# A change to a kernel

A Trainium2 kernel in raw Bass. Each change is traced through the code before it is run; then its result is given, and at the end why.

## The inputs

From the reference program:

~~~python
kernel_name = 'mk_flamingo_gated_d1_seqx_r4_2e12b6'
~~~

The reference program's inputs, by name, type and shape:

~~~text
x: float32 [2, 512, 256]
ctx_1024: float32 [2, 1024, 256]
mask_BxSxS2_bk1: bool [2, 512, 1024]
g_xattn: float32 [1]
g_ffn: float32 [1]
L0_xattn_Wq: float32 [256, 1024]
L0_xattn_Wk: float32 [256, 1024]
L0_xattn_Wv: float32 [256, 1024]
L0_xattn_Wo: float32 [1024, 256]
L0_xattn_bo: float32 [256]
L0_ffn_Wg: float32 [256, 8]
L0_ffn_bg: float32 [8]
L0_ffn_W1: float32 [8, 256, 256]
L0_ffn_b1: float32 [8, 256]
L0_ffn_W2: float32 [8, 256, 256]
L0_ffn_b2: float32 [8, 256]
~~~

## The kernel

This version passes the check below. Parts that the changes do not touch are left out, as marked.

~~~python
from contextlib import ExitStack
import math
import concourse.bass as bass
from concourse import mybir
ALU = mybir.AluOpType
ACT = mybir.ActivationFunctionType
AX = mybir.AxisListType
F32 = mybir.dt.float32
BF16 = mybir.dt.bfloat16
I32 = mybir.dt.int32
U8 = mybir.dt.uint8
U16 = mybir.dt.uint16
P = 128
# ... lines 14 to 22 left out
        self.v_ps = sem(f"v_ps_{kind}")
        self.v_act = sem(f"v_act_{kind}")
        self.v_dve = sem(f"v_dve_{kind}")
# ... lines 26 to 58 left out
        self.earlier = part("earlier", [P, qt, e])
# ... lines 60 to 65 left out
def flamingo_kernel(nc, x, ctx_in, mask, g_xattn, g_ffn, wq, wk, wv, wo, bo, wg, bg, w1, b1, w2, b2, out):
    B, N, D = x.shape
    S = ctx_in.shape[1]
    INNER = wq.shape[1]
    DH = 64
    H = INNER // DH
    E, _, I = w1.shape
# ... lines 73 to 75 left out
    DC = D // P
    IC = I // P
    QT = N // P
    TT = B * QT
    T = B * N
    CK = 256
    KT = CK // P
    NC = S // CK
    KB = 32
    NB = S // KB
    WB = 5
    WK = WB * KB
    M = INNER // P
    PER = 2 * M
    KU = M // 2
# ... lines 91 to 93 left out
    CH = T // P
# ... lines 95 to 100 left out
    with ExitStack() as stack:
        def sb(name, shape, dt=F32):
            return stack.enter_context(nc.sbuf_tensor(name, shape, dt))
        def sem(name):
            return stack.enter_context(nc.semaphore(name))
        wq_sb = sb("wq_sb", [P, DC, INNER])
        wk_sb = sb("wk_sb", [P, DC, INNER])
# ... lines 108 to 119 left out
        ident = sb("ident", [P, P])
        ones = sb("ones", [P, P])
        before = sb("before", [P, P])
# ... lines 123 to 127 left out
        empty_row = sb("empty_row", [P, RW])
        stats = sb("stats", [P, TT, 6])
# ... lines 130 to 135 stand in the diff
        rowmin = sb("rowmin", [P, TT, NB])
        fullrow = sb("fullrow", [P, TT])
# ... lines 138 to 156 left out
        ctxT = sb("ctxT", [P, DC, CK])
        k_sb = sb("k_sb", [P, M, CK])
        v_sb = sb("v_sb", [P, KT, INNER])
# ... lines 160 to 162 left out
        xn = pT[:].rearrange("p a h k n -> p (a h k n)").rearrange("p (t d) -> p t d", d=D)
# ... lines 164 to 193 left out
        over_any = sb("over_any", [1, 1], I32)
# ... lines 195 to 202 left out
        o_bank = stack.enter_context(nc.psum_tensor("o_bank", [P, 2, 512], F32))
        bank = [pair[:, i] for pair in (s_bank[0], s_bank[1], t_bank, o_bank) for i in range(2)]
        s_x = [None] + [sem(f"s_x{b}") for b in range(1, B)]
# ... lines 206 to 208 left out
        s_wk = [sem(f"s_wk{u}") for u in range(1, KU + 1)]
        s_early_ctx = sem("s_early_ctx")
        early_ctxT_ps = sem("early_ctxT_ps")
        early_ctxT = sem("early_ctxT")
# ... lines 213 to 216 left out
        ident_ready = sem("ident_ready")
# ... lines 218 to 223 left out
        ln_ready = sem("ln_ready")
# ... lines 225 to 235 left out
        first = Visit(sem, "first")
# ... lines 237 to 259 left out
        place_ready = sem("place_ready")
        table_ready = sem("table_ready")
        s_empty = sem("s_empty")
# ... lines 263 to 269 left out
        over_listed = sem("over_listed")
        experts = [Experts(sem, name, loads) for name, loads in (("first", 1), ("second", E), ("over", 1))]
# ... lines 272 to 278 stand in the diff
        V_ORDER = (0, 2, 3, 1)
        def xt2_bank(tt):
# ... lines 281 to 288 left out
        JOBS = M
# ... lines 290 to 311 left out
        def wk_cols(u):
            return slice((u - 1) * 2 * P, u * 2 * P)
        def early_k_bank(u):
            return bank[6 if u == KU else u]
        def early_k_dst(u):
            return k_sb[:, 2 * u - 2:2 * u, 0:WK], early_k_bank(u).rearrange("p (m k) -> p m k", m=2)[:, :, 0:WK]
        def window_v_dst(v):
# ... lines 319 to 326 stand in the diff
        @block.sync
        def _(sp):
            def load_x(b):
                sp.dma_start(x_sb[:, b * QT:(b + 1) * QT, :],
                             x[b].rearrange("(q p) d -> p q d", p=P)).then_inc(s_x[b], 16)
# ... lines 332 to 334 left out
            def load_wq(half):
                cols = slice(half * INNER // 2, (half + 1) * INNER // 2)
# ... lines 337 to 345 stand in the diff
            for b in range(1, B):
                load_mask(b)
# ... lines 348 to 355 left out
            def load_first_ctx():
                sp.wait_ge(visits_listed, 1)
                sp.wait_ge(early_ctxT_ps, 1)
                for b in range(B):
                    load_ctx(b, b, sp.value_load(visit[0:1, b, 1:2], min_val=0, max_val=NC - 1)).then_inc(s_first_ctx[b], 16)
# ... lines 361 to 385 left out
            def rest(later_too):
# ... lines 387 to 393 left out
                if later_too:
                    sp.wait_ge(first.k_ps, KU)
                else:
                    sp.wait_ge(first.v_ps, 1)
                for k in range(CH):
                    sp.dma_start(chunk_rows[:, :, k, :], empty_row[:].unsqueeze(1).broadcast_to([P, E, RW]))\
                        .then_inc(s_empty, 16)
# ... lines 401 to 413 left out
                sp.wait_ge(s_sorted, 16 * TT)
# ... lines 415 to 443 left out
        def _(pool):
            nc.gpsimd.memset(ident[:], 0.0).then_inc(pool_step, 1)
            nc.gpsimd.memset(eps[:], EPS).then_inc(ident_ready, 1)
            nc.gpsimd.memset(ones[:], 1.0).then_inc(ident_ready, 1)
            for e in range(E):
                nc.gpsimd.memset(first_w[:, e:e + 1], float(E - e)).then_inc(ident_ready, 1)
            pool.wait_ge(pool_step, 1)
            nc.gpsimd.affine_select(out=ident[:], in_=ident[:], compare_op=ALU.not_equal, fill=1.0, base=0,
                                    pattern=[[-1, P]], channel_multiplier=1).then_inc(ident_ready, 1)
# ... lines 453 to 471 left out
            nc.gpsimd.affine_select(out=before[:], in_=before[:], compare_op=ALU.is_gt, fill=0.0, base=0,
# ... lines 473 to 479 stand in the diff
                nc.gpsimd.tensor_scalar(bo_sb[:], bo_sb[:], gate[:, 0:1], None, ALU.mult).then_inc(pool_step, 1)
                pool.wait_ge(pool_step, 3)
                nc.gpsimd.tensor_tensor(x_sb, x_sb, bo_sb[:].unsqueeze(1).broadcast_to([P, TT, D]),
                                        ALU.add).then_inc(xb_ready, 1)
# ... lines 484 to 486 left out
            def scatter(tt):
                nc.gpsimd.indirect_dma_start(out=sorted_rows, in_=rows[:, tt, :], in_offset=None,
                                             out_offset=bass.IndirectOffsetOnAxis(
                                                 ap=routes[tt // QT].place[:, tt % QT:tt % QT + 1], axis=0))\
                    .then_inc(s_sorted, 16)
# ... lines 492 to 496 left out
            def put_out(g, p):
                pool.wait_ge(experts[g].y_taken, p + 1)
                nc.gpsimd.indirect_dma_start(out=out_rows, in_=srow[g][:, p, 0:D], in_offset=None,
                                             out_offset=bass.IndirectOffsetOnAxis(
                                                 ap=srow[g][:, p, TOKEN:RW].bitcast(I32), axis=0),
                                             bounds_check=T - 1, oob_is_err=False).then_inc(s_out, 16)
            def normalise(S, g, keys, also):
                for u in range(PER):
# ... lines 505 to 507 left out
                    nc.gpsimd.tensor_tensor(part, part, r_col[:, u % PB].rearrange("p i h -> p (i h)")
                                            .unsqueeze(2).broadcast_to([P, 4, keys]), ALU.mult).then_inc(S.pn_ready, 1)
                    also(u)
            def normalise_window(b, also):
                for u in range(PER):
                    job, a = u // 2, u % 2
                    r = r_col[:, u % PB]
                    pool.wait_ge(first.r_col_ready, b * PER + (u + 1))
                    nc.gpsimd.tensor_tensor(window_wide(u), window_wide(u), r.rearrange("p i h -> p (i h)")
                                            .unsqueeze(2).broadcast_to([P, 4, WIDE]), ALU.mult).then_inc(first.pn_ready, 1)
                    nc.gpsimd.tensor_tensor(left_probs[:, job % 2, :, a * DH:(a + 1) * DH]
                                            .rearrange("p i (h k) -> p i h k", h=2), window_left(u),
                                            r.unsqueeze(3).broadcast_to([P, 2, 2, LEFT]), ALU.mult).then_inc(first.pn_ready, 1)
                    also(u)
            def sort_first_batch(u, first_scatter=1):
                if u == first_scatter:
                    pool.wait_ge(s_empty, 16 * CH)
                    pool.wait_ge(place_ready, 1)
                    for q in range(2):
# ... lines 527 to 532 stand in the diff
                pool.reg_mov(left, pool.value_load(visit[0:1, b, 0:1], min_val=1, max_val=NC))
                pool.reg_add(left, left, -1)
                with pool.Fori(0, NC - 1):
                    with pool.If(pool.snap(left) > 0):
                        normalise(later, pool.snap(done) * PER, CK, nothing)
# ... lines 538 to 541 left out
            def rest(later_too):
                if later_too:
                    pool.wait_ge(visits_listed, 1)
                for b in range(B):
# ... lines 546 to 552 stand in the diff
                        add_bo()
                        pool.wait_ge(s_b2, 16)
                        nc.gpsimd.tensor_scalar(b2_sb[:], b2_sb[:], gate[:, 1:2], None, ALU.mult).then_inc(b2_ready, 1)
                for e in range(E):
                    add_b2(0, e, e)
                pool.wait_ge(place_ready, 2)
                for q in range(QT):
# ... lines 560 to 569 stand in the diff
                        with pool.If(used > k):
                            pool.reg_mov(chunk_expert, pool.value_load(over_code[0:1, k:k + 1], min_val=0, max_val=E - 1))
                            e = pool.snap(chunk_expert, min_val=0, max_val=E - 1)
                            pool.wait_ge(experts[2].sxn_ready, k + 1)
                            nc.gpsimd.tensor_tensor(srow[2][:, k, 0:D], srow[2][:, k, 0:D],
                                                    b2_sb[:, bass.ds(e, 1), :].rearrange("p e d -> p (e d)"), ALU.add)\
# ... lines 576 to 589 left out
        def _(act):
            act.dma_start(ctx_sb[:, 0, 0, :], ctx_in[0, LAST * KB:LAST * KB + WIDE, :]).then_inc(s_early_ctx, 16)
            act.dma_start(ctx_sb[0:LEFT, 0, 1, :], ctx_in[0, LAST * KB + WIDE:S, :]).then_inc(s_early_ctx, 16)
            for u in range(1, 3):
                act.dma_start(wk_sb[:, :, wk_cols(u)], wk.rearrange("(c p) n -> p c n", p=P)[:, :, wk_cols(u)])\
                    .then_inc(s_wk[u - 1], 16)
            act.wait_ge(ident_ready, E + 3)
# ... lines 597 to 606 left out
            def take_xt2(tt):
                act.wait_ge(xt2_ps, tt + 1)
                nc.scalar.copy(xnT[:, :, tt * P:(tt + 1) * P],
                               xt2_bank(tt).rearrange("p (c n) -> p c n", c=DC)).then_inc(xt2_sb, 1)
# ... lines 611 to 626 stand in the diff
            act.dma_start(bo_sb[:], bo.unsqueeze(0).broadcast_to([P, D])).then_inc(s_small, 16)
            act.dma_start(bg_sb[:], bg.unsqueeze(0).broadcast_to([P, E])).then_inc(s_small, 16)
# ... lines 629 to 632 left out
            def take_q(b, m):
                act.wait_ge(q_ps, b * M + m + 1)
                nc.scalar.copy(q_sb[:, b, m, :], bank[m % 4]).then_inc(q_odd if m % 2 else q_even, 1)
# ... lines 636 to 645 left out
            def take_pT(S, g, u):
# ... lines 647 to 649 left out
                nc.scalar.copy(pT[:, u % 2, 0].rearrange("p t n -> p (t n)"), bank[4]).then_inc(S.pT_act, 1)
            def take_o(S, g, u, slot):
                act.wait_ge(S.o_ready, g + (u + 1))
                nc.scalar.copy(*o_dst(slot, u)).then_inc(S.o_act, 1)
            def take_ctxT(S, n):
                act.wait_ge(S.ctxT_ps, n + (2 if S is later else 1))
                nc.scalar.copy(ctxT[:].rearrange("p c k -> p (c k)"), bank[0]).then_inc(S.ctxT_ready, 1)
# ... lines 657 to 660 left out
            def window_exp(b, u):
                m, j = unit_of(u)
                for i in range(2):
                    act.wait_ge(first.negm_ready, 4 * b * PER + (4 * u + 2 * i + 2))
                    for h in range(2):
                        at = (slice(None), 2 * j + i, slice(2 * m + h, 2 * m + h + 1))
                        last = nc.scalar.activation(window_part(u, i, h), window_part(u, i, h), ACT.Exp,
                                                    bias=negm_run[at], scale=-1.0, accum_out=l_run[at])
                last.then_inc(first.probs_ready, 1)
            def job_pT_wide(b, job):
                act.wait_ge(first.ptrans_ready, 3 * (b * JOBS + job) + 2)
                if job >= 1:
                    act.wait_ge(first.o_ready, b * JOBS + job)
                nc.scalar.copy(wide_pT[:, 1].rearrange("p h n -> p (h n)"), bank[5]).then_inc(first.pT_act, 1)
            def attend_window(b, fill, also):
                if b > 0:
                    for u in range(0, KU, 2):
                        act.wait_ge(first.k_ps, (b - 1) * KU + (u + 1))
                        nc.scalar.copy(*window_k_dst(u + 1)).then_inc(first.k_act, 1)
                        also(f"k{u}")
                else:
                    for u in range(2):
                        window_exp(b, u)
                act.wait_ge(first.v_ps, b * 3 + 1)
                nc.scalar.copy(*window_v_dst(0)).then_inc(first.v_act, 1)
# ... lines 686 to 696 stand in the diff
                        fill(0)
                    job_pT_wide(b, job)
                for k in range(1, 4):
                    fill(k)
            def attend(S, n, slot, sums, fill, also):
                g = n * PER
                for u in range(0, KU, 2):
                    act.wait_ge(S.k_ps, n * KU + (u + 1))
                    nc.scalar.copy(*k_dst(u + 1)).then_inc(S.k_act, 1)
                    also(f"k{u}")
                for u in range(AHEAD):
                    take_exp(S, g, u, sums)
                    act.wait_ge(S.v_ps, n * VU + (2 * u + 1))
                    nc.scalar.copy(*v_dst(V_ORDER[2 * u])).then_inc(S.v_act, 1)
# ... lines 711 to 748 left out
            def take_sxT(X, p):
# ... lines 750 to 752 left out
                nc.scalar.copy(sxT[:, p % 2, :], bank[p % 2][:, 0:D]).then_inc(X.sxT_ready, 1)
# ... lines 754 to 759 left out
                    last = nc.scalar.activation(hT[:, p % 2, at], hT_bank(p)[:, at], ACT.Gelu, bias=bias(ic))
                last.then_inc(X.hT_ready, 1)
# ... lines 762 to 768 stand in the diff
                nc.scalar.copy(xnT[:, 0, N:T], bank[4]).then_inc(pro_act, 1)
                act.wait_ge(pro_ps, 4)
                nc.scalar.copy(xnT[:, 1, N:T], bank[5]).then_inc(pro_act, 1)
                for b in range(B):
# ... lines 773 to 785 left out
                    also = no_fill if b == 0 else first_batch_xt2
# ... lines 787 to 818 left out
                with act.If(act.value_load(over_any[0:1, 0:1], min_val=0, max_val=1) > 0):
                    act.wait_ge(over_listed, 1)
                    used = act.value_load(over_used[0:1, 0:1], min_val=0, max_val=NV)
                    for k in range(NV):
                        with act.If(used > k):
# ... lines 824 to 827 left out
                            nc.scalar.copy(h_sb[:, 0, :], bank[4][:, 0:I]).then_inc(experts[2].h_ready, 1)
# ... lines 829 to 845 left out
        def _(dve):
# ... lines 847 to 852 left out
            def variance(tiles):
                for t in tiles:
                    last = nc.vector.bn_stats(stats[:, t, :], x_sb[:, t, :])
                then(last)
                for t in tiles:
                    last = nc.vector.bn_aggr(rows[:, t, MEAN:MEAN + 2], stats[:, t, :])
                last.then_inc(var_ready, 1)
            def norm(a, z, dst, ready):
                stds[0] += 1
                dve.wait_ge(std_ready, stds[0])
                then(nc.vector.reciprocal(rows[:, a:z, RSTD:RSTD + 1].rearrange("p t o -> p (t o)"), std[:, a:z]))
                for t in range(a, z):
                    nc.vector.tensor_scalar(dst[:, t, :], x_sb[:, t, :], rows[:, t, MEAN:MEAN + 1],
                                            rows[:, t, RSTD:RSTD + 1], ALU.subtract, ALU.mult).then_inc(ready, 1)
            def take_q(b, m):
                dve.wait_ge(q_ps, b * M + m + 1)
# ... lines 869 to 926 left out
            def first_norm(t):
                dve.wait_ge(first_std, t + 1)
# ... lines 929 to 934 stand in the diff
                first_norm(t - 1)
            first_norm(QT - 1)
            dve.sem_inc(var_ready, 1)
            dve.wait_ge(pro_ps, 2)
            nc.vector.tensor_copy(xnT[:, 1, 0:N], bank[5]).then_inc(pro_dve, 1)
# ... lines 940 to 951 stand in the diff
            dve.reg_mov(done, 0)
            left = dve.alloc_register("dve_left")
            def route_logits(b):
# ... lines 955 to 968 left out
            def route_earlier(b):
                R = routes[b]
                then(nc.vector.memset(R.earlier[:, 0, :], 0.0))
                for q in range(1, QT):
                    then(nc.vector.tensor_tensor(R.earlier[:, q, :], R.earlier[:, q - 1, :], R.onehot[:, q - 1, :],
                                                 ALU.add))
            def route_rank(b):
                R = routes[b]
                dve.wait_ge(rank_ps, b + 1)
                base = chunk_row if b == 0 else routes[b - 1].next_row
                nc.vector.tensor_tensor(R.rank[:], bank[5][:, 64:64 + E], base[:], ALU.add).then_inc(rank_taken, 1)
                if b == 0:
                    last = nc.vector.scalar_tensor_tensor(R.next_row[:], bank[5][:, 64 + E:64 + 2 * E], float(P), base[:],
                                                          ALU.max, ALU.add)
                else:
                    last = nc.vector.tensor_tensor(R.next_row[:], bank[5][:, 64 + E:64 + 2 * E], base[:], ALU.add)
                last.then_inc(rank_taken, 1)
                dve.wait_ge(rank_taken, 2 * b + 2)
            def route_place(b):
                R = routes[b]
                then(nc.vector.tensor_tensor(R.place_e[:], R.earlier[:], R.rank[:].unsqueeze(1).broadcast_to([P, QT, E]),
                                             ALU.add))
                then(nc.vector.tensor_tensor(R.place_e[:], R.place_e[:], R.onehot[:], ALU.mult))
                then(nc.vector.tensor_reduce(R.place_f[:], R.place_e[:], AX.X, ALU.add))
                nc.vector.tensor_copy(R.place[:], R.place_f[:]).then_inc(place_ready, 1)
            def over_test():
                then(nc.vector.tensor_tensor(over_rows[:], routes[1].next_row[0:1, :], chunk_row[0:1, :], ALU.subtract))
                then(nc.vector.tensor_reduce(over_most[:], over_rows[:], AX.X, ALU.max))
                nc.vector.tensor_scalar(over_any[:], over_most[:], 2.0 * P, None, ALU.is_gt).then_inc(over_ready, 1)
# ... lines 998 to 1016 left out
            def second_norm(tt):
                dve.wait_ge(wo_ready, tt + 1)
                nc.vector.scalar_tensor_tensor(x_sb[:, tt, :], bank[6 + tt % 2][:, 0:D], gate[:, 0:1], x_sb[:, tt, :],
                                               ALU.mult, ALU.add).then_inc(x2_ready, 1)
# ... lines 1021 to 1027 left out
            def bias_chunk(p):
                dve.wait_ge(experts[1].sxn_ready, p + 1)
                row = srow[1][:, p, 0:D]
                nc.vector.tensor_tensor(row, row, b2_sb[:, p, :], ALU.add).then_inc(experts[1].b2_added, 1)
# ... lines 1032 to 1067 left out
            def window_max(b, u):
                m, j = unit_of(u)
                if u >= PB:
                    dve.wait_ge(first.ptrans_ready, 3 * (b * JOBS + (u - PB) // 2) + 3)
                dve.wait_ge(first.scores_ready, b * PER + (u + 1))
                for i in range(2):
                    q = 2 * j + i
                    for h in range(2):
                        nc.vector.tensor_tensor_reduce(window_part(u, i, h),
                                                       s_bank[u % 2][:, h, i * CK:i * CK + WK],
                                                       maskneg[:, q, 0:WK], -SCALE, LARGEST, ALU.add, ALU.min,
                                                       negm_run[:, q, 2 * m + h:2 * m + h + 1]).then_inc(first.negm_ready, 1)
            def window_sum(b, u):
                m, j = unit_of(u)
                dve.wait_ge(first.probs_ready, b * PER + (u + 1))
                if u >= PB:
                    dve.wait_ge(first.pn_ready, 2 * (b * PER + (u - PB + 1)))
                nc.vector.reciprocal(r_col[:, u % PB], l_run[:, 2 * j:2 * j + 2, 2 * m:2 * m + 2])\
                    .then_inc(first.r_col_ready, 1)
            def job_pT_rest(b, job):
                for part, (dst, src) in enumerate(((wide_pT[:, 0].rearrange("p h n -> p (h n)"), bank[4]),
                                                   (left_pT, bank[7][:, HALF:]))):
                    dve.wait_ge(first.ptrans_ready, 3 * (b * JOBS + job) + 1 + 2 * part)
                    if job >= 1:
                        dve.wait_ge(first.o_ready, b * JOBS + job)
                    nc.vector.tensor_copy(dst, src).then_inc(first.pT_dve, 1)
            def job_o(b, job):
                quad, j = job // 2, job % 2
# ... lines 1096 to 1101 stand in the diff
                    nc.vector.tensor_scalar(maskneg[:, :, 0:WK], mask_sb[:, b * QT:(b + 1) * QT, bass.ds(w * KB, WK)],
                                            -BIG, None, ALU.mult).then_inc(first.mask_ready, 1)
                    for u in range(1, KU, 2):
                        dve.wait_ge(first.k_ps, (b - 1) * KU + (u + 1))
                        nc.vector.tensor_copy(*window_k_dst(u + 1)).then_inc(first.k_dve, 1)
                    dve.wait_ge(first.mask_ready, b)
                also("k")
                for u in range(2):
# ... lines 1110 to 1131 stand in the diff
                    if job >= 1:
                        job_o(b, job - 1)
                    if job + 1 < JOBS:
# ... lines 1135 to 1140 stand in the diff
                fill(3)
            def attend(S, n, b, slot, c, low, total, fill, also):
                g = n * PER
                nc.vector.tensor_scalar(maskneg[:], mask_sb[:, b * QT:(b + 1) * QT, bass.ds(c * CK, CK)],
                                        -BIG, None, ALU.mult).then_inc(S.mask_ready, 1)
                for u in range(1, KU, 2):
                    dve.wait_ge(S.k_ps, n * KU + (u + 1))
# ... lines 1148 to 1150 left out
                for u in range(AHEAD):
                    take_max(S, g, u, low)
                    also(f"v{u}")
                    dve.wait_ge(S.v_ps, n * VU + (2 * u + 2))
                    nc.vector.tensor_copy(*v_dst(V_ORDER[2 * u + 1])).then_inc(S.v_dve, 1)
# ... lines 1156 to 1185 left out
            def route_first_batch(where):
                if where == "k":
                    route_logits(0)
                    route_earlier(0)
                elif where == "v0":
                    route_rank(0)
                elif where == "v1":
                    route_place(0)
            def first_batch_straight(where):
                route_first_batch(where)
                if where == M - 2:
                    first_rows(range(2))
                elif where == M - 1:
                    first_rows(range(3, 6))
            def later_visits(b):
                dve.reg_mov(left, dve.value_load(visit[0:1, b, 0:1], min_val=1, max_val=NC))
                dve.reg_add(left, left, -1)
                with dve.Fori(0, NC - 1) as i:
                    with dve.If(dve.snap(left) > 0):
# ... lines 1205 to 1215 left out
                        nc.vector.tensor_tensor(w_new[:], w_new[:], lsum[:], ALU.mult).then_inc(merge_step, 1)
                        dve.wait_ge(merge_step, ks + 2)
                        nc.vector.tensor_tensor(l_run[:], w_old[:], w_new[:], ALU.add).then_inc(merge_step, 1)
# ... lines 1219 to 1222 left out
                        nc.vector.tensor_tensor(w_new[:], w_new[:], l_inv[:], ALU.mult).then_inc(merge_step, 1)
# ... lines 1224 to 1230 left out
                        dve.wait_ge(first.o_act, (b + 1) * M)
                        dve.wait_ge(first.o_dve, (b + 1) * M)
                        dve.wait_ge(later.o_act, (k + 1) * M)
                        dve.wait_ge(later.o_dve, (k + 1) * M)
                        for m in range(M):
                            if m + 1 < M:
                                if m >= 1:
                                    dve.wait_ge(merge_ps, k * M + m)
                                widen(m + 1)
                            dve.wait_ge(merge_ps, k * M + (m + 1))
# ... lines 1241 to 1243 left out
                            dve.wait_ge(merged, k * M + (m + 1))
                            last = nc.vector.tensor_tensor(oT[:, b, m, :], oT[:, b, m, :], oT[:, B, m, :], ALU.add)
# ... lines 1246 to 1248 left out
                        dve.reg_add(done, done, 1)
                        dve.reg_add(left, left, -1)
# ... lines 1251 to 1257 stand in the diff
                    if b > 0:
                        dve.wait_ge(xb_ready, 1)
# ... lines 1260 to 1277 left out
                route_earlier(1)
                route_rank(1)
                route_place(1)
                take_y(0, 1)
                take_y(0, 2)
# ... lines 1283 to 1288 stand in the diff
                        norm_chunk(1, e)
                    if 1 <= e <= E:
# ... lines 1291 to 1297 stand in the diff
                        with dve.If(used > k):
                            dve.wait_ge(experts[2].s_rows[0], 16 * (k + 1))
# ... lines 1300 to 1313 left out
        def _(pe):
            pe.sem_inc(later.ctxT_ps, 1)
            def keep_busy(count):
# ... lines 1317 to 1323 stand in the diff
                for c in range(DC):
                    last = nc.tensor.transpose(bank[4 + c][:, i * P:(i + 1) * P],
                                               xn[:, b * QT + i, c * P:(c + 1) * P], ident[:])
                    if i == QT - 1:
                        last.then_inc(pro_ps, 1)
            def early_context():
# ... lines 1330 to 1334 left out
                last.then_inc(early_ctxT_ps, 1)
            def early_keys(u):
                pe.wait_ge(s_wk[u - 1], 16)
                for i in range(2):
                    m = 2 * u - 2 + i
                    for c in range(DC):
                        last = nc.tensor.matmul(early_k_bank(u)[:, i * CK:i * CK + WK], wk_sb[:, c, m * P:(m + 1) * P],
                                                ctxT[:, c, 0:WK], start=(c == 0), stop=(c == DC - 1))
                last.then_inc(early_k_ps, 1)
            def visit_sums():
                pe.wait_ge(visit_part, B)
# ... lines 1346 to 1360 stand in the diff
            done = pe.alloc_register("pe_done")
            pe.reg_mov(done, 0)
            left = pe.alloc_register("pe_left")
            def project_tile(tt):
                b, q = tt // QT, tt % QT
                if q == 1:
                    pe.wait_ge(first.o_dve, (b + 1) * M)
# ... lines 1368 to 1398 left out
            def project_q(b, m):
                if m >= 4:
                    pe.wait_ge(q_odd if m % 2 else q_even, b * KU + m // 2 - 1)
                elif b > 0:
                    pe.wait_ge(first.negm_ready, 4 * (b * PER - 1 + m // 2))
                if b == 0 and m == 1:
                    pe.wait_ge(early_k, KU)
# ... lines 1406 to 1415 left out
            def context(S, n, b):
# ... lines 1417 to 1420 left out
                pe.wait_ge(q_even, (b + 1) * KU - 1)
# ... lines 1422 to 1426 left out
            def window_context(b):
                pe.wait_ge(s_first_ctx[b], 32)
                pe.wait_ge(q_even, (b + 1) * KU - 1)
# ... lines 1430 to 1434 left out
            def attend_window(b, fill, also):
                g = b * PER
                def scores(u):
                    m, j = unit_of(u)
                    if u >= 2:
                        pe.wait_ge(first.negm_ready, 4 * g + 4 * (u - 1))
                    for i in range(2):
                        q = 2 * j + i
                        for h in range(2):
                            last = nc.tensor.matmul(s_bank[u % 2][:, h, i * CK:i * CK + WK],
                                                    q_sb[head_rows[h], b, m, q * P:(q + 1) * P],
                                                    k_sb[head_rows[h], m, 0:WK], start=True, stop=True)
                    last.then_inc(first.scores_ready, 1)
                def transposes(job):
                    if job >= 1:
                        pe.wait_ge(first.pT_dve, b * PER + 2 * job)
                    for a in range(2):
                        u = 2 * job + a
                        pe.wait_ge(first.pn_ready, 2 * (g + u) + 1)
                        if a == 1 and job >= 1:
                            pe.wait_ge(first.pT_act, b * JOBS + job)
                        for i in range(2):
                            for h in range(2):
                                last = nc.tensor.transpose(bank[4 + a][:, h * HALF + i * P:h * HALF + (i + 1) * P],
                                                           window_wide(u)[:, 2 * i + h, :], ident[:])
                        last.then_inc(first.ptrans_ready, 1)
                    if job >= 1:
                        pe.wait_ge(first.o_dve, b * JOBS + job)
                    else:
                        pe.wait_ge(first.v_act, b * 2 + 2)
                        pe.wait_ge(first.v_dve, b * 2 + 2)
                    pe.wait_ge(first.pn_ready, 2 * (g + 2 * job + 2))
                    for i in range(2):
                        last = nc.tensor.transpose(bank[7][:, HALF + i * P:HALF + (i + 1) * P], left_probs[:, job % 2, i, :],
                                                   ident[:])
                    last.then_inc(first.ptrans_ready, 1)
                def values(job):
                    quad = job // 2
                    pe.wait_ge(first.pT_dve, b * PER + 2 * job + 2)
                    if job >= 1:
                        pe.wait_ge(first.o_dve, b * JOBS + job)
# ... lines 1476 to 1478 left out
                    for a in range(2):
                        if a == 1:
                            pe.wait_ge(first.pT_act, b * JOBS + (job + 1))
# ... lines 1482 to 1486 left out
                def project_v(v):
                    for c in range(DC):
                        if v < 2:
                            by_head = wv_sb[:, c, :].rearrange("p (m h d) -> p h m d", h=2, d=DH)
                            last = nc.tensor.matmul(window_v_dst(v)[1], ctxT[:, c, wide_keys[v]], by_head[:, v],
                                                    start=(c == 0), stop=(c == DC - 1))
                        else:
                            by_slot = wv_sb[:, c, :].rearrange("p (g s d) -> p s g d", s=4, d=DH)
                            for s in range(4):
                                last = nc.tensor.matmul(bank[7][left_rows[s], 0:256], ctxT[:, c, left_keys[s % 2]], by_slot[:, s],
                                                        start=(c == 0), stop=(c == DC - 1))
                    last.then_inc(first.v_ps, 1)
                pe.wait_ge(q_even, (b + 1) * KU)
                pe.wait_ge(q_odd, (b + 1) * KU)
                if b > 0:
                    pe.wait_ge(first.ctxT_ready, b)
                    for u in range(1, 1 + KU):
                        for i in range(2):
                            m = 2 * u - 2 + i
                            for c in range(DC):
                                last = nc.tensor.matmul(bank[u % 4][:, i * CK:i * CK + WK],
                                                        wk_sb[:, c, m * P:(m + 1) * P], ctxT[:, c, 0:WK],
                                                        start=(c == 0), stop=(c == DC - 1))
                        last.then_inc(first.k_ps, 1)
                        also(f"k{u}")
                    pe.wait_ge(x2_ready, b * QT)
                    project_v(0)
                    pe.wait_ge(first.k_act, (b - 1) * 2 + 2)
                    pe.wait_ge(first.k_dve, (b - 1) * 2 + 2)
                    scores(0)
                    scores(1)
                else:
                    scores(0)
                    scores(1)
                    pe.wait_ge(s_wv, 16)
# ... lines 1522 to 1533 stand in the diff
                        fill(0)
                    if job == 0:
                        pe.wait_ge(first.v_act, b * 2 + 1)
                    else:
                        values(job - 1)
                    if job + 1 == JOBS and b > 0:
                        fill(0)
                    transposes(job)
                fill(1)
                values(JOBS - 1)
                fill(2)
                fill(3)
            def attend(S, n, b, fill, also):
                g = n * PER
                def scores(u):
                    m, j = u // 2, u % 2
                    if u >= 2:
                        pe.wait_ge(S.negm_ready, 4 * g + 4 * (u - 1))
                    for i in range(2):
                        q = 2 * j + i
                        for h in range(2):
                            last = nc.tensor.matmul(s_bank[u % 2][:, h, i * CK:(i + 1) * CK],
                                                    q_sb[head_rows[h], b, m, q * P:(q + 1) * P],
                                                    k_sb[head_rows[h], m, :], start=True, stop=True)
                    last.then_inc(S.scores_ready, 1)
# ... lines 1559 to 1569 left out
                def values(u):
# ... lines 1571 to 1573 left out
                    if u >= 2:
                        pe.wait_ge(S.o_dve if u % 2 else S.o_act, n * M + u // 2)
# ... lines 1576 to 1581 left out
                def project_v(v):
                    t, half = v // (INNER // 512), v % (INNER // 512)
                    for c in range(DC):
                        last = nc.tensor.matmul(bank[4 + v], ctxT[:, c, t * P:(t + 1) * P],
                                                wv_sb[:, c, half * 512:(half + 1) * 512],
                                                start=(c == 0), stop=(c == DC - 1))
                    last.then_inc(S.v_ps, 1)
                pe.wait_ge(q_even, (b + 1) * KU)
                pe.wait_ge(q_odd, (b + 1) * KU)
# ... lines 1591 to 1728 left out
            def rest(later_too):
# ... lines 1730 to 1733 left out
                for b in range(B):
# ... lines 1735 to 1749 left out
                    also = no_fill if b == 0 else first_batch_logits
# ... lines 1751 to 1851 left out
~~~

## The check

Each version is built for the chip and then run in the instruction-level simulator with its race detector on. The run must end, and the outputs must be finite and agree with the reference within bounds. A version can fail by a data race, a semaphore race, a deadlock, NaN or inf, wrong values, a read of memory that it has not written, or a refusal by the build. The simulator fills memory that was never written with NaN and refuses most reads of bytes that still belong to an earlier tile.

## Change 1, to the kernel above

~~~diff
--- before.py
+++ after.py
@@ -130,6 +130,7 @@
         std = sb("std", [P, TT])
         eps = sb("eps", [P, 1])
         warm = sb("warm", [P, 1])
+        of_slot = sb("of_slot", [P, 2])
         xnT = sb("xnT", [P, DC, T])
         q_sb = sb("q_sb", [P, B, M, N])
         w1_sb = q_sb[:, 0].rearrange("p m n -> p (m n)").rearrange("p (e c i) -> p e c i", e=E, c=DC)
@@ -272,7 +273,7 @@
         b2_ready = sem("b2_ready")
         empty_ready = sem("empty_ready")
         s_out = sem("s_out")
-        left_zero = sem("left_zero")
+        slot_ready = sem("slot_ready")
         head_rows = [slice(r * DH, (r + 1) * DH) for r in range(2)]
         def hT_bank(p):
             return bank[2 + p % 2]
@@ -319,8 +320,9 @@
             return v_sb[:, 0, v * 512:(v + 1) * 512], bank[(4, 6)[v]]
         v_left = v_sb[:, 1, 0:INNER // 2].rearrange("p (g h d) -> p g h d", h=2, d=DH)
         left_rows = [slice(s * LEFT, (s + 1) * LEFT) for s in range(4)]
-        def left_v_dst(s):
-            return v_left[left_rows[s], :, s % 2, :], bank[7][left_rows[s], 0:256].rearrange("p (g d) -> p g d", d=DH)
+        V1_AT, LEFT_AT = (2, 3), (3, 2)
+        def left_v_dst(h):
+            return v_left[:, :, h, :], bank[7][:, 0:256].rearrange("p (g d) -> p g d", d=DH)
         def o_dst(slot, u):
             return oT[:, slot, u // 2, (u % 2) * CK:(u % 2 + 1) * CK], bank[6 + u % 2][:, 0:CK]
         block = stack.enter_context(nc.Block())
@@ -337,9 +339,10 @@
                 sp.dma_start(wq_sb[:, :, cols], wq.rearrange("(c p) n -> p c n", p=P)[:, :, cols]).then_inc(s_wq[half], 16)
             for q in range(QT):
                 sp.dma_start(x_sb[:, q, :], x[0, q * P:(q + 1) * P, :]).then_inc(s_x_tile[q], 16)
-            for u in range(3, KU + 1):
-                sp.dma_start(wk_sb[:, :, wk_cols(u)], wk.rearrange("(c p) n -> p c n", p=P)[:, :, wk_cols(u)])\
-                    .then_inc(s_wk[u - 1], 16)
+                if q >= 2:
+                    u = q + 1
+                    sp.dma_start(wk_sb[:, :, wk_cols(u)], wk.rearrange("(c p) n -> p c n", p=P)[:, :, wk_cols(u)])\
+                        .then_inc(s_wk[u - 1], 16)
             load_wq(0)
             load_mask(0)
             load_wq(1)
@@ -473,7 +476,6 @@
                                     pattern=[[1, P]], channel_multiplier=-1).then_inc(route_const, 1)
             nc.gpsimd.memset(empty_row[:, 0:TOKEN], 0.0).then_inc(empty_ready, 1)
             nc.gpsimd.memset(empty_row[:, TOKEN:RW].bitcast(I32), NOWHERE).then_inc(empty_ready, 1)
-            nc.gpsimd.memset(v_sb[:, 1, :], 0.0).then_inc(left_zero, 1)
             def add_bo():
                 pool.wait_ge(gate_ready, 1)
                 pool.wait_ge(ln_ready, TT)
@@ -527,6 +529,12 @@
                         scatter(q)
                 elif u in (first_scatter + 2, first_scatter + 4):
                     scatter((u - first_scatter) // 2 + 1)
+            def sort_window_batch(u):
+                if u in (3, 5, 7, 9):
+                    if u == 3:
+                        pool.wait_ge(s_empty, 16 * CH)
+                        pool.wait_ge(place_ready, 1)
+                    scatter((u - 3) // 2)
             def nothing(u):
                 pass
             def later_visits(b):
@@ -546,7 +554,7 @@
                     if later_too:
                         normalise(first, b * PER, CK, nothing if b == 0 else sort_first_batch)
                     else:
-                        normalise_window(b, nothing if b == 0 else sort_first_batch)
+                        normalise_window(b, nothing if b == 0 else sort_window_batch)
                     if later_too:
                         later_visits(b)
                     if b == 0:
@@ -560,10 +568,12 @@
                     scatter(QT + q)
                 for e in range(E):
                     put_out(0, e)
-                for e in range(E):
+                for e in range(E - 1):
                     put_out(1, e)
                 pool.wait_ge(over_ready, 1)
-                with pool.If(pool.value_load(over_any[0:1, 0:1], min_val=0, max_val=1) > 0):
+                any_over = pool.value_load(over_any[0:1, 0:1], min_val=0, max_val=1)
+                put_out(1, E - 1)
+                with pool.If(any_over > 0):
                     pool.wait_ge(over_listed, 1)
                     used = pool.value_load(over_used[0:1, 0:1], min_val=0, max_val=NV)
                     for k in range(NV):
@@ -611,16 +621,19 @@
             def take_early_k(u):
                 act.wait_ge(early_k_ps, u)
                 nc.scalar.copy(*early_k_dst(u)).then_inc(early_k, 1)
-            act.wait_ge(early_ctxT_ps, 1)
-            nc.scalar.copy(ctxT[:, :, 0:WK], bank[7].rearrange("p (c k) -> p c k", c=DC)[:, :, 0:WK]).then_inc(early_ctxT, 1)
             for t in range(QT):
                 act.wait_ge(first_var, t + 1)
                 nc.scalar.activation(std[:, t:t + 1], rows[:, t, VAR:VAR + 1], ACT.Sqrt, bias=eps[:]).then_inc(first_std, 1)
-            for u in range(1, KU):
+                if t == 1:
+                    act.wait_ge(early_ctxT_ps, 1)
+                    nc.scalar.copy(ctxT[:, :, 0:WK], bank[7].rearrange("p (c k) -> p c k", c=DC)[:, :, 0:WK])\
+                        .then_inc(early_ctxT, 1)
+            for u in range(1, 3):
                 take_early_k(u)
             act.wait_ge(pro_ps, 1)
             nc.scalar.copy(xnT[:, 0, 0:N], bank[4]).then_inc(pro_act, 1)
-            take_early_k(KU)
+            for u in range(3, KU + 1):
+                take_early_k(u)
             act.dma_start(gate_in[:, 0:1], g_xattn.unsqueeze(0).broadcast_to([P, 1])).then_inc(s_small, 16)
             act.dma_start(gate_in[:, 1:2], g_ffn.unsqueeze(0).broadcast_to([P, 1])).then_inc(s_small, 16)
             act.dma_start(b1_rows, b1).then_inc(s_b1, 16)
@@ -686,11 +699,17 @@
                 if b > 0:
                     for u in range(2):
                         window_exp(b, u)
-                act.wait_ge(first.v_ps, b * 3 + 3)
-                nc.scalar.copy(*left_v_dst(0))
-                nc.scalar.copy(*left_v_dst(1)).then_inc(first.v_act, 1)
+                if b == 0:
+                    window_exp(b, 2)
+                act.wait_ge(first.v_ps, b * 3 + LEFT_AT[b])
+                nc.scalar.activation(*left_v_dst(0), ACT.Identity, scale=of_slot[:, 0:1]).then_inc(first.v_act, 1)
+                if b > 0:
+                    window_exp(b, 2)
+                window_exp(b, 3)
                 for job in range(JOBS):
-                    if job + 1 < JOBS:
+                    if job == 0:
+                        pass
+                    elif job + 1 < JOBS:
                         for u in (2 * job + 2, 2 * job + 3):
                             window_exp(b, u)
                     else:
@@ -762,7 +781,7 @@
             def expert_bias(e):
                 return lambda ic: b1T[:, ic, e:e + 1]
             def rest(later_too):
-                act.wait_ge(left_zero, 1)
+                act.wait_ge(slot_ready, 1)
                 if later_too:
                     take_ctxT(first, 0)
                 act.wait_ge(pro_ps, 3)
@@ -929,6 +948,9 @@
                 then(nc.vector.reciprocal(rows[:, t, RSTD:RSTD + 1], std[:, t:t + 1]))
                 nc.vector.tensor_scalar(xn[:, t, :], x_sb[:, t, :], rows[:, t, MEAN:MEAN + 1], rows[:, t, RSTD:RSTD + 1],
                                         ALU.subtract, ALU.mult).then_inc(ln_ready, 1)
+            dve.wait_ge(ident_ready, E + 3)
+            nc.vector.tensor_reduce(of_slot[:], ident[:].rearrange("p (s h k) -> p h s k", s=2, h=2), AX.XY, ALU.add)\
+                .then_inc(slot_ready, 1)
             first_variance(0)
             for t in range(1, QT):
                 first_variance(t)
@@ -940,12 +962,12 @@
             any_visible(0)
             any_visible(1)
             then(nc.vector.tensor_scalar(maskneg[:, :, 0:WK], mask_sb[:, 0:QT, LAST * KB:S], -BIG, None, ALU.mult))
+            dve.wait_ge(s_x[1], 16)
+            variance(range(QT, TT))
+            norm(QT, TT, xn, ln_ready)
             find_windows()
             dve.wait_ge(b1_ps, 1)
             nc.vector.tensor_copy(b1T[:].rearrange("p c e -> p (c e)"), bank[7][:, 0:IC * E]).then_inc(b1_ready, 1)
-            dve.wait_ge(s_x[1], 16)
-            variance(range(QT, TT))
-            norm(QT, TT, xn, ln_ready)
             for m in range(5, M, 2):
                 take_q(0, m)
             done = dve.alloc_register("dve_done")
@@ -1096,6 +1118,10 @@
                 dve.wait_ge(first.o_ready, b * JOBS + job + 1)
                 nc.vector.tensor_copy(oT[:, b, 2 * quad:2 * quad + 2, j * HALF:(j + 1) * HALF],
                                       o_bank[:, :, 0:HALF]).then_inc(first.o_dve, 1)
+            def take_left_v(b):
+                dve.wait_ge(first.v_ps, b * 3 + LEFT_AT[b])
+                dst, src = left_v_dst(1)
+                nc.vector.tensor_scalar(dst, src, of_slot[:, 1:2], None, ALU.mult).then_inc(first.v_dve, 1)
             def attend_window(b, w, fill, also):
                 g = b * PER
                 if b > 0:
@@ -1110,22 +1136,23 @@
                     window_max(b, u)
                 also("v0")
                 window_sum(b, 0)
+                window_max(b, 2)
+                if b > 0:
+                    take_left_v(b)
+                window_sum(b, 1)
+                dve.wait_ge(first.v_ps, b * 3 + V1_AT[b])
+                nc.vector.tensor_copy(*window_v_dst(1)).then_inc(first.v_dve, 1)
+                window_max(b, 3)
                 if b == 0:
-                    window_sum(b, 1)
-                dve.wait_ge(first.v_ps, b * 3 + 2)
-                nc.vector.tensor_copy(*window_v_dst(1)).then_inc(first.v_dve, 1)
-                also("v1")
-                if b > 0:
-                    window_sum(b, 1)
-                dve.wait_ge(first.v_ps, b * 3 + 3)
-                nc.vector.tensor_copy(*left_v_dst(2))
-                nc.vector.tensor_copy(*left_v_dst(3)).then_inc(first.v_dve, 1)
+                    take_left_v(b)
                 for job in range(JOBS):
-                    if job + 1 < JOBS:
+                    if 1 <= job and job + 1 < JOBS:
                         window_max(b, 2 * job + 2)
                     if job >= 1:
                         window_sum(b, 2 * job + 1)
-                    if job + 1 < JOBS:
+                    if job == 0:
+                        pass
+                    elif job + 1 < JOBS:
                         window_max(b, 2 * job + 3)
                     else:
                         fill(0)
@@ -1135,6 +1162,8 @@
                         window_sum(b, 2 * job + 2)
                     job_pT_rest(b, job)
                     also(job)
+                    if job == 0:
+                        also("v1")
                 fill(1)
                 job_o(b, JOBS - 1)
                 fill(2)
@@ -1251,7 +1280,7 @@
                     with dve.Else():
                         dve.nop()
             def rest(later_too):
-                dve.wait_ge(left_zero, 1)
+                dve.wait_ge(slot_ready, 1)
                 if later_too:
                     list_visits()
                 for b in range(B):
@@ -1283,6 +1312,7 @@
                 over_test()
                 for e in range(3, E):
                     take_y(0, e)
+                any_over = dve.value_load(over_any[0:1, 0:1], min_val=0, max_val=1)
                 for e in range(E + 3):
                     if e < E:
                         dve.wait_ge(experts[1].s_rows[e], 16)
@@ -1291,7 +1321,7 @@
                         bias_chunk(e - 1)
                     if e >= 3:
                         take_y(1, e - 3)
-                with dve.If(dve.value_load(over_any[0:1, 0:1], min_val=0, max_val=1) > 0):
+                with dve.If(any_over > 0):
                     over_table()
                     used = dve.value_load(over_used[0:1, 0:1], min_val=0, max_val=NV)
                     for k in range(NV):
@@ -1317,7 +1347,7 @@
                 for _ in range(count):
                     nc.tensor.matmul(bank[0][:, 0:P], ones[:], ones[:], start=True, stop=True)
             pe.wait_ge(ident_ready, 2)
-            keep_busy(5)
+            keep_busy(7)
             pe.wait_ge(ident_ready, E + 3)
             def xn_transpose(b, i):
                 pe.wait_ge(ln_ready, b * QT + i + 1)
@@ -1346,15 +1376,15 @@
                 nc.tensor.matmul(bank[6][0:1, 0:B * NB], ones[:, 0:1], visit_p[:].rearrange("p b c -> p (b c)"),
                                  start=True, stop=True).then_inc(visit_ps, 1)
             early_context()
-            keep_busy(2)
+            keep_busy(4)
             pe.wait_ge(early_ctxT, 1)
             early_keys(1)
             xn_transpose(0, 0)
+            xn_transpose(0, 1)
             early_keys(2)
-            xn_transpose(0, 1)
             xn_transpose(0, 2)
+            xn_transpose(0, 3)
             early_keys(3)
-            xn_transpose(0, 3)
             early_keys(4)
             pe.wait_ge(s_wq[0], 16)
             pe.wait_ge(pro_act, 1)
@@ -1522,12 +1552,19 @@
                     pe.wait_ge(pro_act, 3)
                     pe.wait_ge(b1_ready, 1)
                     project_v(0)
+                if b > 0:
+                    project_v(2)
                 also("v0")
+                scores(2)
                 project_v(1)
-                project_v(2)
+                scores(3)
+                if b == 0:
+                    project_v(2)
                 also("v1")
                 for job in range(JOBS):
-                    if job + 1 < JOBS:
+                    if job == 0:
+                        pass
+                    elif job + 1 < JOBS:
                         scores(2 * job + 2)
                         scores(2 * job + 3)
                     elif b == 0:
~~~

### Trace

1. The diff, hunk by hunk.
- New SBUF tensor `of_slot` [128, 2]; semaphore `left_zero` replaced by `slot_ready`.
- `V1_AT, LEFT_AT = (2, 3), (3, 2)`; `left_v_dst(h)` now spans 128 partitions of `v_left` and `bank[7][:, 0:256]`.
- SP: `wk` loads 3 and 4 interleaved with the `x` tiles.
- Pool: memset of `v_sb[:, 1, :]` removed; `sort_window_batch` scatters at u = 3, 5, 7, 9; `over_any` loaded before `put_out(1, E-1)`.
- ACT prologue: `ctxT` copy (bank 7) after t = 1; `take_early_k(3)` after the bank 4 copy.
- ACT `attend_window`: one Identity with `scale=of_slot[:, 0:1]`; exps 2 and 3 moved ahead of the job loop; waits `slot_ready`.
- DVE: `tensor_reduce` of `ident` into `of_slot`; `variance`/`norm` before `find_windows()`; `take_left_v`; `window_max` 2, 3 moved up; `also("v1")` moved behind job 0; `any_over` loaded early.
- PE: `keep_busy` counts, order of transposes and `early_keys`; `scores(2)`, `scores(3)` and `project_v(2)` reordered.

2. Sizes. `PER = 2*M`, `KU = M//2`; `s_wk` units 1, 2 on ACT and 3, 4 on SP give KU = 4, M = 8, INNER = 1024, PER = 16, JOBS = 8. QT = 4 (`xn_transpose(0, 0..3)`), B = 2. WK = 160, WIDE = 128, LEFT = 32. The SP loop at q = 2, 3 loads u = 3, 4: the same two loads as before.

3. `of_slot`. The rearrange `(s h k)` with s = 2, h = 2 gives k = 32; summing over s and k gives `of_slot[p, h] = 1` where `(p // 32) % 2 == h`. Slot s of `left_rows` used head `s % 2`, so the mask matches. `ident` is read behind `dve.wait_ge(ident_ready, E + 3)`; both readers of `of_slot` sit behind `wait_ge(slot_ready, 1)` in `rest`. `v_left` is columns 0:512 of `v_sb[:, 1]`, g = 4; h = 0 and h = 1 together write all 512 columns on 128 partitions, so the memset is replaced there. `project_v(2)` writes all four `left_rows` of `bank[7][:, 0:256]`, so no NaN is multiplied by zero. Operands: one PSUM input with an fp32 SBUF pointer scalar on DVE, PSUM input and pointer scale on ACT; legal.

4. `first.v_ps` numbering. b = 0: PE order is v0, v1, v2, counts 1, 2, 3; `V1_AT[0] = 2`, `LEFT_AT[0] = 3`. b = 1: order v0, v2, v1, counts 4, 5, 6; left waits 3 + 2 = 5, v1 waits 3 + 3 = 6. Both agree. `v_act` and `v_dve` still get two increments per batch, so `transposes(0)` waits `b*2 + 2` on each before it writes bank 7.

5. Does anything keep the two readers of bank 7 apart? Before the change ACT read partitions 0:64 (`left_v_dst(0)`, `(1)`) and DVE read 64:128 (`(2)`, `(3)`): different quadrants. Now both read `bank[7][:, 0:256]` on all four quadrants. The Trainium skill, "PSUM — Partial Sum Buffer", states that two different engines on one bank and quadrant at once raise a collision error, read against read included.
- b = 0, ACT: `window_exp(0, 2)`, `wait_ge(first.v_ps, 3)`, the Identity, increment of `v_act` to 2.
- b = 0, DVE: `window_max(0, 3)`, `wait_ge(first.v_ps, 3)`, the `tensor_scalar`, increment of `v_dve` to 2.
- What ACT has waited on from DVE before its read: `negm_ready` up to 4*2 + 4 = 12, the last increment of `window_max(0, 2)`. The DVE read comes later, after the v1 copy and `window_max(0, 3)`, and `v_dve` is awaited by PE only. ACT's read is not behind DVE's.
- What DVE has waited on from ACT: `probs_ready` 1 and 2 in `window_sum(0, 0)`, `(0, 1)`. Those come from exps 0 and 1, issued before the Identity. Through PE: `scores_ready` 4 and `v_ps` 3; PE's waits up to there are `negm_ready`, `s_wv`, `pro_act`, `b1_ready`, and its first wait on `v_act` is in the job loop, after `project_v(2)`. `also("v0")` on PE is `no_fill` for b = 0. DVE's read is not behind ACT's.
Both reads are released by the same count, `v_ps` = 3, with no edge between them: an unordered pair on one bank and the same quadrants.

6. The same pair at b = 1. ACT waits `v_ps` 5 after exps 0, 1 (`negm_ready` 64 + 8); DVE runs `window_sum(1, 0)`, `window_max(1, 2)`, then waits `v_ps` 5. DVE has seen `probs_ready` 17, which precedes the Identity; ACT has seen nothing past `window_max(1, 1)`. The conflict repeats.

7. Can the new order stall before that? b = 0: `scores(2)` needs `negm_ready` 4 (max 0), `scores(3)` needs 8 (max 1); DVE's max 2 needs `scores_ready` 3, the v1 copy `v_ps` 2, max 3 `scores_ready` 4. Each is produced earlier on PE without a wait on a later DVE step. `window_max` waits on `ptrans_ready` when u >= PB; the value of PB is left out. ACT's exp 3 needs `negm_ready` 16, given before `take_left_v(0)`. No cycle in the printed waits.

8. Prologue banks. `early_k_bank` gives banks 1, 2, 3, 6; transposes write banks 4, 5; the ACT copy of bank 7 still precedes `early_keys(1)` via `early_ctxT`. `project_q(0, 1)` waits `early_k` >= 4, which covers banks 1 to 3. ACT at t = 1 waits `early_ctxT_ps`, which PE's `early_context()` gives first; its body is left out. The moved `variance`/`norm` needs `std_ready` from ACT, in lines also left out.

9. Routing at b = 1. `route_place(0)` now follows job 0 on DVE, and Pool waits `place_ready` at u = 3 after incrementing `pn_ready` for u = 3. DVE reaches `also("v1")` after `job_pT_rest(1, 0)`, which needs `pn_ready` for u = 0, 1 only. `r_col_ready` for u = 3 comes from `window_sum(b, 3)` in job 1, after `also("v1")`, so the place is issued before Pool waits for it. Scatter indices (u − 3)//2 = 0..3 cover QT.

10. `any_over` on DVE. `over_test()` writes `over_any` and increments `over_ready`; the load now follows the `take_y(0, e)` loop with no printed wait on `over_ready`. The body of `take_y` is left out; the spot lies late in the kernel. On Pool the load stays behind `pool.wait_ge(over_ready, 1)`.

11. Weighing. Step 5 holds on every schedule: ACT and DVE read bank 7 on all quadrants with only the common wait on `first.v_ps`, in the first window of batch 0. It comes before the possible `over_any` ordering gap of step 10, which would be of the same class. The forecast is a PSUM bank conflict reported as a data race.

Verdict before the run: it fails with a data race (chance of passing: 14 in 100).

### Result

The version failed with a data race.

~~~text
PsumBankConflict: PSUM bank conflict (core 0): Activation READ(o_bank) and the earlier DVE READ(o_bank) both use PSUM bank 7, partitions 0-31, and nothing orders them: the earlier instruction is DVE instruction #97 and engine Activation is only synchronized with DVE instructions through #86.
Prior Instruction I-4339 : DVE TensorScalarPtr wait:S[v_ps_first]>=3 out=[dt.float32@v_sb_set+1088:[[2048, 128], [128, 4], [1, 64]]] in=[dt.float32@o_bank_set+512:[[1024, 128], [1, 256]], dt.float32@of_slot_set+1:[[2, 128], [1, 1]]] op0=AluOpType.mult reverse0=False op1=AluOpType.bypass reverse1=False apply_transpose=False is_tensor_scalar_addr=False is_scalar_tensor_tensor=False is_tensor_tensor_scan=False negate_second_output=False  update:S[v_dve_first]++1
Current Instruction I-2017 : ACT Activation wait:S[v_ps_first]>=3 out=[dt.float32@v_sb_set+1024:[[2048, 128], [128, 4], [1, 64]]] in=[dt.float32@o_bank_set+512:[[1024, 128], [1, 256]], 0, dt.float32@of_slot_set:[[2, 128], [1, 1]], 0] func=ActivationFunctionType.Identity  update:S[v_act_first]++1
~~~

## Trying a fix

Step 5 found this, and step 6 its repeat at b = 1. The reader of `of_slot_set+1` is DVE #97, the `tensor_scalar` of `take_left_v`; the other is ACT's Identity, which has seen DVE only through #86. A wait on `first.v_act` orders them; step 10's `over_any` load also has no printed wait on `over_ready`.

~~~diff
--- before.py
+++ after.py
@@ -1121,4 +1121,5 @@
             def take_left_v(b):
                 dve.wait_ge(first.v_ps, b * 3 + LEFT_AT[b])
+                dve.wait_ge(first.v_act, b * 2 + 2)
                 dst, src = left_v_dst(1)
                 nc.vector.tensor_scalar(dst, src, of_slot[:, 1:2], None, ALU.mult).then_inc(first.v_dve, 1)
@@ -1313,4 +1314,5 @@
                 for e in range(3, E):
                     take_y(0, e)
+                dve.wait_ge(over_ready, 1)
                 any_over = dve.value_load(over_any[0:1, 0:1], min_val=0, max_val=1)
                 for e in range(E + 3):
~~~

Counts 2 and 4 of `v_act` are the two Identities, so each DVE read of bank 7 follows ACT's. ACT reaches them needing at most `window_max(0, 2)` or `window_max(1, 1)`, both earlier on DVE, so no cycle appears. `over_ready` is raised by DVE before its new wait. The remaining risk is a second fault in batch 1 or the tail, where bodies are left out and the stopped run had not reached. Chance of passing: 80 in 100.

The patched version passed the check.

The run confirms that `dve.wait_ge(first.v_act, b * 2 + 2)` closes the race in both batches without a deadlock; the patched version was not run on a chip. This cures the fault and gives up the overlap of the two bank 7 reads. The `over_ready` wait was not tested alone: its need rests on the left-out body of `take_y`, so it may be spare order.

## Why change 1 failed

The deciding rule is from the Trainium skill, "PSUM — Partial Sum Buffer": two engines must not access one bank and quadrant at once, read against read included. Before the change, the partition split of `left_rows[s]` kept the two reads in disjoint quadrants. By that page a run on a chip in which the two reads overlap would end with status 1004 and mostly wrong read data; no chip run was made.

The trace in hindsight. Step 5 decided it and holds in its conclusion. Its list of PE's waits omits the printed waits on `q_even` and `q_odd`, which count `take_q` copies and do not order the two reads. The failing run stopped before the repeat of step 6. Step 2 fixed WIDE = 128 and LEFT = 32 without their defining lines, and steps 7, 8 and 10 rested on left-out lines (`PB`, `early_context`, `std_ready`, `take_y`). The patched version keeps the prologue order of step 8, which passed the check. It puts a wait before the early load of step 10, so whether that load raced without one stays open. The pass settles nothing about the chip.

To carry over. When a PSUM evacuation shared by ScalarE and VectorE changes from a split by partitions to a split by output columns, list the bank and quadrants each engine now reads. A common wait on the producer's semaphore does not order the two readers.
